# A change to a kernel

A Trainium2 kernel in raw Bass. Each change is traced through the code before it is run; then its result is given, and at the end why.

## The inputs

From the reference program:

~~~python
kernel_name = 'mk_gnn_preln_d1_gnn_r8_3833f6'
~~~

The reference program's inputs, by name, type and shape:

~~~text
x: float32 [12500, 160]
src: int32 [200000]
dst: int32 [200000]
edge_attr_4: float32 [200000, 4]
edge_attr_64: float32 [200000, 64]
node_vec1: float32 [12500, 1]
L0_gnn_lin1_ws: float32 [64, 64]
L0_gnn_lin1_wv: float32 [32, 32]
L0_gnn_fc_w1: float32 [64, 64]
L0_gnn_fc_w2: float32 [64, 224]
L0_gnn_sc_ws: float32 [64, 96]
L0_gnn_sc_wv: float32 [32, 32]
L0_gnn_lin2_ws: float32 [96, 96]
L0_gnn_lin2_wv: float32 [128, 32]
~~~

## The kernel

This version passes the check below. Parts that the changes do not touch are left out, as marked.

~~~python
import math
from contextlib import ExitStack
import concourse.bass as bass
from concourse import mybir
F32 = mybir.dt.float32
I32 = mybir.dt.int32
F32R = mybir.dt.float32r
ALU = mybir.AluOpType
ACT = mybir.ActivationFunctionType
AX = mybir.AxisListType
P = 128
NODES, EDGES, FEAT = 12500, 200000, 160
NS, NV, HID, WNUM = 64, 32, 64, 224
VEC = 3 * NV
OUTS = 96
NODE_TILES = -(-NODES // P)
NODES_PAD = NODE_TILES * P
GROUP = 7
NODE_ITERS = NODE_TILES // (2 * GROUP)
assert NODE_ITERS * 2 * GROUP == NODE_TILES
TILES_W = 3
SLOTS = 64
STEP_TILES = 2 * TILES_W
PAIRS = STEP_TILES // 2
STEPS = -(-EDGES // (STEP_TILES * P))
STEPS += STEPS % 2
ITERS = STEPS // 2
TILES = (STEPS + 1) * STEP_TILES
WINDOWS = 2 * (STEPS + 1)
ACC_COLS = NODES_PAD + SLOTS
PASSES = -(-NODES // SLOTS)
M_A, M_C, M_FZ, M_DX, M_DY, M_B, M_DZ, M_FX, M_FY, MSG = 0, 64, 160, 192, 224, 256, 320, 352, 384, 416
MSG_ROW = M_DX + 2 * (M_FY - M_DX)
W_AB, W_C, W_F, W_D = 0, 128, 160, 192
TURNED_AT = (0, 192, 96)
B_ROW = (32, 0, 64)
CROSS = ((0, 0, 2, -1), (0, 96, 1, 1), (1, 64, 0, -1), (1, 96, 2, 1), (2, 0, 1, -1), (2, 32, 0, 1))
HALF = 160
BANK = 512
WARM_UP = 5
SC_S = 1.0 / math.sqrt(64.0)
SC_V = 1.0 / math.sqrt(32.0)
LIN2 = 0.25 / math.sqrt(HID)
LIN2_S = LIN2 / math.sqrt(96.0)
LIN2_V = LIN2 / math.sqrt(128.0)
def build(nc, x, a_t, src_t, dst_t, ea_t, es_t, lin1_ws, lin1_wv, fc_w1, fc_w2, sc_ws, sc_wv,
          lin2_ws, lin2_wv, y):
    table = nc.dram_tensor("h_table", (NODES_PAD, FEAT), F32, kind="Internal").ap()
    ctx = ExitStack()
    with ctx:
        def sb(name, shape, dt=F32):
            return ctx.enter_context(nc.sbuf_tensor(name, shape, dt))
        k = dict(
            ident=sb("ident", [P, P]), iota=sb("iota", [P, SLOTS]),
            wv=sb("wv", [P, 4, OUTS]), ws=sb("ws", [P, 2, OUTS]),
            fc1=sb("fc1", [P, P]), fc2=sb("fc2", [P, 2, WNUM], F32R),
            l1s=sb("l1s", [NS, NS]), l1v=sb("l1v", [VEC, VEC]),
            scs=sb("scs", [NS, OUTS]), scv=sb("scv", [VEC, OUTS]),
            a=sb("a", [P, NODE_TILES]),
            src=sb("src_sb", [P, TILES], I32), ea=sb("ea", [P, TILES, 4]),
            rel=sb("rel", [P, TILES]),
            base=sb("base", [1, 2 + WINDOWS], I32), span=sb("span", [1, 1], I32),
            acc=sb("acc", [OUTS, 2, ACC_COLS]),
        )
        setup(nc, k, a_t, src_t, dst_t, ea_t, lin1_ws, lin1_wv, fc_w1, fc_w2, sc_ws, sc_wv,
              lin2_ws, lin2_wv)
        node_stage(nc, k, x, table)
        with ExitStack() as inner:
            bufs = edge_buffers(nc, inner)
            edge_pass(nc, k, bufs, table, es_t, "first")
            further_passes(nc, k, bufs, table, es_t)
        finish_stage(nc, k, x, y)
def setup(nc, k, a_t, src_t, dst_t, ea_t, lin1_ws, lin1_wv, fc_w1, fc_w2, sc_ws, sc_wv,
          lin2_ws, lin2_wv):
    chunks = [(c, min(P, WINDOWS - c)) for c in range(0, WINDOWS, P)]
    nch = len(chunks)
    with ExitStack() as ctx:
        def sb(name, shape, dt=F32):
            return ctx.enter_context(nc.sbuf_tensor(name, shape, dt))
        def sem(name):
            return ctx.enter_context(nc.semaphore(name))
# ... lines 82 to 90 left out
        turned = [ctx.enter_context(nc.psum_tensor(f"turned{n}", [P, nch, P], F32)) for n in range(2)]
        spread = ctx.enter_context(nc.psum_tensor("spread", [P, 2 * BANK], F32))
# ... lines 93 to 103 left out
        s_chain = sem("vector_chain")
        block = ctx.enter_context(nc.Block())
        loads = []
        @block.sync
        def _(sp):
            sp.dma_start(dst_i[:, :], dst_t).then_inc(s_dst, 16)
            sp.wait_ge(s_zero, 4)
            wv, ws = k["wv"], k["ws"]
            to = [
                (k["fc1"][0:64, 0:64], fc_w1), (k["fc1"][64:128, 64:128], fc_w1),
                (fc2_in[0:64, :], fc_w2), (fc2_in[64:128, :], fc_w2),
                (k["l1s"][:, :], lin1_ws), (k["scs"][:, :], sc_ws),
                (ws[64:128, 0, :], lin2_ws[0:64, :]),
                (ws[32:64, 0, :], lin2_ws[64:96, :]), (ws[32:64, 1, :], lin2_ws[64:96, :]),
                (ws[64:96, 1, :], lin2_ws[64:96, :]),
            ]
            for c in range(3):
                d = slice(NV * c, NV * c + NV)
                to += [(k["l1v"][d, d], lin1_wv), (k["scv"][d, d], sc_wv)]
                at = B_ROW[c]
                to += [(wv[at:at + 64, c, d], lin2_wv[0:64, :]),
                       (wv[NV + NV * c:2 * NV + NV * c, 3, d], lin2_wv[64:96, :])]
            to += [(wv[row:row + NV, c, NV * i:NV * i + NV], lin2_wv[96:128, :]) for c, row, i, _ in CROSS]
            for dst, of in to:
                sp.dma_start(dst, of).then_inc(s_w, 16)
            loads.append(len(to))
            sp.wait_ge(s_tab, 48)
        @block.scalar
        def _(act):
            act.dma_start(k["src"][:, :], src_t).then_inc(s_tab, 16)
            act.dma_start(k["ea"][:, :, :], ea_t).then_inc(s_tab, 16)
            act.dma_start(k["a"][:, :], a_t).then_inc(s_tab, 16)
        @block.gpsimd
        def _(pool):
            pool.memset(k["ident"][:, :], 0.0).then_inc(s_ident, 1)
            pool.wait_ge(s_ident, 1)
            pool.affine_select(out=k["ident"][:, :], in_=k["ident"][:, :], compare_op=ALU.not_equal,
                               fill=1.0, base=0, pattern=[[-1, P]], channel_multiplier=1)\
                .then_inc(s_ident, 1)
            pool.iota(k["iota"][:, :], pattern=[[1, SLOTS]], base=0, channel_multiplier=0,
                      allow_small_or_imprecise_dtypes=True).then_inc(s_ident, 1)
            pool.memset(ones[:, :], 1.0).then_inc(s_ident, 1)
            pool.memset(k["acc"][:, :, NODES_PAD:ACC_COLS], 0.0).then_inc(s_ident, 1)
        @block.vector
        def _(dve):
            for t in ("wv", "ws"):
                dve.memset(k[t][:, :, :], 0.0).then_inc(s_zero, 1)
            dve.memset(k["fc1"][:, :], 0.0).then_inc(s_zero, 1)
            dve.memset(k["l1v"][:, :], 0.0)
            dve.memset(k["scv"][:, :], 0.0).then_inc(s_zero, 1)
            dve.memset(ends[:, :, :], 0.0).then_inc(s_chain, 1)
            dve.wait_ge(s_dst, 16)
            dve.tensor_copy(k["rel"][:, :], dst_i[:, :]).then_inc(s_chain, 1)
            dve.wait_ge(s_chain, 2)
            by_window = k["rel"][:, :].rearrange("p (w t) -> p w t", t=TILES_W)
            dve.tensor_reduce(least[:, :], by_window, axis=AX.X, op=ALU.min).then_inc(s_ends, 1)
            dve.tensor_reduce(most[:, :], by_window, axis=AX.X, op=ALU.max).then_inc(s_ends, 1)
            dve.wait_ge(s_turned, 2)
            for n, op in ((0, ALU.min), (1, ALU.max)):
                for j, (_, m) in enumerate(chunks):
                    dve.tensor_reduce(ends[0:m, n, j:j + 1], turned[n][0:m, j, :], axis=AX.X, op=op)\
                       .then_inc(s_chain, 1)
            dve.wait_ge(s_chain, 2 + 2 * nch)
            dve.wait_ge(s_ident, 3)
            for j in range(nch):
                last = dve.tensor_scalar(diag[:, j, :], k["ident"][:, :], ends[:, 0, j:j + 1], None, ALU.mult)
                last.then_inc(s_diag, 1)
            dve.tensor_sub(ends[:, 1, :], ends[:, 1, :], ends[:, 0, :]).then_inc(s_chain, 1)
            dve.wait_ge(s_chain, 3 + 2 * nch)
            dve.tensor_reduce(width[:, 0:1], ends[:, 1, :], axis=AX.X, op=ALU.max).then_inc(s_width, 1)
            dve.wait_ge(s_spread, 1)
            dve.tensor_copy(base_all[:, :], spread[:, 0:WINDOWS]).then_inc(s_chain, 1)
            dve.memset(k["base"][:, 0:2], NODES_PAD)
            dve.wait_ge(s_chain, 4 + 2 * nch)
            dve.tensor_copy(k["base"][:, 2:2 + WINDOWS], base_all[0:1, :])
            dve.tensor_tensor(by_window, by_window,
                              base_all[:, :].unsqueeze(2).broadcast_to([P, WINDOWS, TILES_W]),
                              ALU.subtract)
            dve.wait_ge(s_wturned, 1)
            dve.tensor_reduce(width[0:1, 1:2], spread[0:1, 2 * BANK - P:2 * BANK], axis=AX.X, op=ALU.max)\
               .then_inc(s_chain, 1)
            dve.wait_ge(s_chain, 5 + 2 * nch)
            dve.tensor_copy(k["span"][:, :], width[0:1, 1:2])
            dve.wait_ge(s_w, 16 * loads[0])
            dve.tensor_scalar_mul(k["l1s"][:, :], k["l1s"][:, :], SC_S)
            dve.tensor_scalar_mul(k["l1v"][:, :], k["l1v"][:, :], SC_V)
            dve.tensor_scalar_mul(k["scs"][:, :], k["scs"][:, :], SC_S)
            dve.tensor_scalar_mul(k["scv"][:, :], k["scv"][:, :], SC_V)
            wv, ws = k["wv"], k["ws"]
            dve.tensor_scalar_mul(ws[:, :, :], ws[:, :, :], LIN2_S).then_inc(s_chain, 1)
            dve.tensor_scalar_mul(wv[:, :, :], wv[:, :, :], LIN2_V).then_inc(s_chain, 1)
            dve.wait_ge(s_chain, 7 + 2 * nch)
            dve.tensor_scalar_mul(ws[32:64, :, :], ws[32:64, :, :], 1.0 / math.sqrt(3.0))
            dve.tensor_scalar_mul(ws[64:96, 1, :], ws[64:96, 1, :], 1.0 / math.sqrt(3.0))
            for c, row, i, sign in CROSS:
                w = wv[row:row + NV, c, NV * i:NV * i + NV]
                dve.tensor_scalar_mul(w, w, sign / math.sqrt(2.0))
            dve.tensor_copy(k["fc2"][:, 0, :], fc2_in[:, :]).then_inc(s_chain, 1)
            dve.wait_ge(s_chain, 8 + 2 * nch)
            dve.tensor_sub(k["fc2"][:, 1, :], fc2_in[:, :], k["fc2"][:, 0, :].bitcast(F32))
        @block.tensor
        def _(pe):
            pe.wait_ge(s_ident, 2)
            for n, ends_of in enumerate((least, most)):
                pe.wait_ge(s_ends, n + 1)
                for j, (c, m) in enumerate(chunks):
                    last = pe.transpose(turned[n][0:m, j, :], ends_of[:, c:c + m], k["ident"][:, :])
                last.then_inc(s_turned, 1)
            pe.wait_ge(s_ident, 4)
            pe.wait_ge(s_diag, nch)
            for j, (c, m) in enumerate(chunks):
                last = pe.matmul(spread[:, c:c + m], ones[:, :], diag[:, j, 0:m], start=True, stop=True)
            last.then_inc(s_spread, 1)
            pe.wait_ge(s_width, 1)
            pe.wait_ge(s_chain, 4 + 2 * nch)
            pe.transpose(spread[0:1, 2 * BANK - P:2 * BANK], width[:, 0:1], k["ident"][:, :])\
              .then_inc(s_wturned, 1)
def warm_up(pe, k, ps):
    for _ in range(WARM_UP):
        pe.matmul(ps[:, :], k["ident"][:, :], k["rel"][:, 0:BANK], start=True, stop=True)
def node_stage(nc, k, x, table):
    TURN = 2 * GROUP
    chunks = [(0, 4), (4, 7), (7, 11), (11, 14)]
    assert chunks[-1][1] == TURN
    x_v = x.rearrange("(t p) f -> p t f", p=P)
    table_v = table.rearrange("(t p) f -> p t f", p=P)
    with ExitStack() as ctx:
        def sb(name, shape, dt=F32):
            return ctx.enter_context(nc.sbuf_tensor(name, shape, dt))
        def sem(name):
            return ctx.enter_context(nc.semaphore(name))
        def pb(name):
            return [ctx.enter_context(nc.psum_tensor(f"{name}{n}", [P, BANK], F32)) for n in range(2)]
        xin = sb("xin", [P, TURN, FEAT])
        stats = sb("stats", [P, TURN, 6])
        mv = sb("mv", [P, TURN, 2])
        std = sb("std", [P, TURN])
        rstd = sb("rstd", [P, TURN])
        warm = sb("sqrt_table_loaded", [1, 1])
        shift = sb("shift", [P, TURN])
        h = sb("h", [P, TURN, FEAT])
        hts = sb("hts", [NS, 2, P])
        htv = sb("htv", [VEC, 2, P])
        rows = sb("rows", [P, TURN, FEAT])
        ps_ts, ps_tv = pb("scalars_turned"), pb("vectors_turned")
        ps_r, ps_s = pb("node_rows"), pb("node_self")
        x_in = [sem(f"x_in{c}") for c in range(len(chunks))]
        stats_ok = sem("stats_ready")
        stats_seen = sem("stats_seen")
        mv_ok = sem("mean_var_ready")
        var_ok = sem("var_ready")
        std_ok = sem("std_ready")
        rstd_ok = sem("rstd_ready")
        shift_ok = sem("shift_ready")
        h_ok = sem("h_ready")
        turned = sem("h_turned")
        hts_ok, htv_ok = sem("hT_scalars_ready"), sem("hT_vectors_ready")
        lin_ok = sem("linear1_done")
        rows_ok = sem("rows_ready")
        self_ok = sem("self_kept")
        out_done = [sem(f"rows_out{g}") for g in range(2)]
        rows_free = [sem(f"rows_free{g}") for g in range(2)]
        block = ctx.enter_context(nc.Block())
        def turns(engine, body):
            with engine.Fori(0, NODE_ITERS - 1) as i:
                body(i, 2 * TURN)
            body(NODE_ITERS - 1, TURN)
        def load(sp, turn, c):
            lo, hi = chunks[c]
            sp.dma_start(xin[:, lo:hi, :], x_v[:, bass.ds(turn * TURN + lo, hi - lo), :]).then_inc(x_in[c], 16)
        @block.sync
        def _(sp):
            for c in range(len(chunks)):
                load(sp, 0, c)
            with sp.Fori(0, NODE_ITERS - 1) as i:
                for c in range(len(chunks)):
                    sp.wait_ge(h_ok, i * TURN + chunks[c][1])
                    load(sp, i + 1, c)
        @block.gpsimd
        def _(pool):
            def store(i, g):
                pool.wait_ge(rows_ok, i * TURN + (g + 1) * GROUP + 2)
                pool.dma_start(table_v[:, bass.ds(i * TURN + g * GROUP, GROUP), :],
                               rows[:, g * GROUP:(g + 1) * GROUP, :]).then_inc(out_done[g], 16)
            for g in range(2):
                pool.sem_inc(rows_free[g], 1)
            store(0, 0)
            with pool.Fori(0, NODE_ITERS - 1) as i:
                for g in range(2):
                    store(i + g, 1 - g)
                    pool.wait_ge(out_done[g], 16 * i + 16)
                    pool.sem_inc(rows_free[g], 1)
            store(NODE_ITERS - 1, 1)
            for g in range(2):
                pool.wait_ge(out_done[g], 16 * NODE_ITERS)
        @block.vector
        def _(dve):
            def stat(i, t):
                for c, (lo, _) in enumerate(chunks):
                    if t % TURN == lo:
                        dve.wait_ge(x_in[c], 16 * (i + t // TURN) + 16)
                dve.bn_stats(stats[:, t % TURN, :], xin[:, t % TURN, :]).then_inc(stats_ok, 1)
            def mean_var(i, t):
                dve.wait_ge(stats_ok, i * TURN + t + GROUP)
                dve.sem_inc(stats_seen, 1)
                for n in range(t, t + GROUP):
                    dve.bn_aggr(mv[:, n % TURN, :], stats[:, n % TURN, :]).then_inc(mv_ok, 1)
                grp = slice(t % TURN, t % TURN + GROUP)
                dve.wait_ge(mv_ok, i * TURN + t + GROUP)
                dve.tensor_scalar_add(std[:, grp], mv[:, grp, 1], 1e-5).then_inc(var_ok, 1)
            def normal(i, t):
                grp = slice(t % TURN, t % TURN + GROUP)
                dve.wait_ge(std_ok, 2 * i + t // GROUP + 1)
                dve.reciprocal(rstd[:, grp], std[:, grp]).then_inc(rstd_ok, 1)
                dve.wait_ge(rstd_ok, 2 * i + t // GROUP + 1)
                dve.scalar_tensor_tensor(out=shift[:, grp], in0=mv[:, grp, 0], scalar=-1.0,
                                         in1=rstd[:, grp], op0=ALU.mult, op1=ALU.mult)\
                   .then_inc(shift_ok, 1)
            def row(i, t):
                if t % GROUP == 0:
                    dve.wait_ge(rows_free[t // GROUP], i + 1)
                dve.wait_ge(lin_ok, i * TURN + t + 1)
                dve.tensor_scalar(rows[:, t, :], ps_r[t % 2][:, 0:FEAT],
                                  k["a"][:, bass.ds(i * TURN + t, 1)], None, ALU.mult)\
                   .then_inc(rows_ok, 1)
            def body(i, until):
                for t in range(TURN):
                    dve.wait_ge(turned, i * TURN + t + 1)
                    dve.tensor_copy(hts[:, t % 2, :], ps_ts[t % 2][0:NS, 0:P]).then_inc(hts_ok, 1)
                    if t:
                        row(i, t - 1)
                    half = t // GROUP * GROUP + GROUP
                    if half < until:
                        at = t % GROUP
                        for n in ((0, 1), (2, 3), (4, 5, 6))[at] if at < 3 else ():
                            stat(i, half + n)
                        if at == 3:
                            mean_var(i, half)
                        if at == 4:
                            normal(i, half)
                row(i, TURN - 1)
            dve.sem_inc(rows_ok, 2)
            for t in range(GROUP):
                stat(0, t)
            mean_var(0, 0)
            normal(0, 0)
            turns(dve, body)
        @block.scalar
        def _(act):
            def relu(i, t):
                if t % GROUP == 0:
                    act.wait_ge(shift_ok, 2 * i + t // GROUP + 1)
                n = t % TURN
                act.activation(h[:, n, :], xin[:, n, :], ACT.Relu, bias=shift[:, n:n + 1],
                               scale=rstd[:, n:n + 1]).then_inc(h_ok, 1)
            def keep(i, t):
                act.wait_ge(lin_ok, i * TURN + t + 1)
                act.activation(k["acc"][:, :, bass.ds((i * TURN + t) * P, P)],
                               ps_s[t % 2][0:OUTS, 0:2 * P].rearrange("p (a n) -> p a n", a=2),
                               ACT.Copy).then_inc(self_ok, 1)
            def root(i, t):
                grp = slice(t % TURN, t % TURN + GROUP)
                act.wait_ge(var_ok, 2 * i + t // GROUP + 1)
                act.activation(std[:, grp], std[:, grp], ACT.Sqrt).then_inc(std_ok, 1)
            def body(i, until):
                act.activation(warm[:, :], k["ident"][0:1, 0:1], ACT.Sqrt)
                for t in range(TURN):
                    act.wait_ge(turned, i * TURN + t + 1)
                    act.activation(htv[:, t % 2, :], ps_tv[t % 2][0:VEC, 0:P], ACT.Copy).then_inc(htv_ok, 1)
                    if t + 2 < until:
                        relu(i, t + 2)
                    if t:
                        keep(i, t - 1)
                    half = t // GROUP * GROUP + GROUP
                    if half < until and t % GROUP == 3:
                        root(i, half)
                keep(i, TURN - 1)
            act.sem_inc(self_ok, 2)
            root(0, 0)
            relu(0, 0)
            relu(0, 1)
            turns(act, body)
        @block.tensor
        def _(pe):
            def turn(i, t):
                pe.wait_ge(h_ok, i * TURN + t + 1)
                pe.transpose(ps_tv[t % 2][0:VEC, 0:P], h[:, t % TURN, NS:FEAT], k["ident"][:, :])
                pe.transpose(ps_ts[t % 2][0:NS, 0:P], h[:, t % TURN, 0:NS], k["ident"][:, :])\
                  .then_inc(turned, 1)
            def body(i, until):
                for t in range(TURN):
                    if t + 1 < until:
                        turn(i, t + 1)
                    hs, hv = hts[:, t % 2, :], htv[:, t % 2, :]
                    pe.wait_ge(rows_ok, i * TURN + t + 1)
                    pe.wait_ge(hts_ok, i * TURN + t + 1)
                    pe.matmul(ps_r[t % 2][:, 0:NS], hs, k["l1s"][:, :], start=True, stop=True)
                    pe.wait_ge(htv_ok, i * TURN + t + 1)
                    pe.matmul(ps_r[t % 2][:, NS:FEAT], hv, k["l1v"][:, :], start=True, stop=True)
                    pe.wait_ge(self_ok, i * TURN + t + 1)
                    pe.matmul(ps_s[t % 2][0:OUTS, 0:P], k["scv"][:, :], hv, start=True, stop=True)
                    pe.matmul(ps_s[t % 2][0:OUTS, P:2 * P], k["scs"][:, :], hs, start=True, stop=True)\
                      .then_inc(lin_ok, 1)
            warm_up(pe, k, ps_r[0])
            turn(0, 0)
            turns(pe, body)
def edge_buffers(nc, ctx):
    def sb(name, shape, dt=F32):
        return ctx.enter_context(nc.sbuf_tensor(name, shape, dt))
    def pb(name, banks=1):
        return ctx.enter_context(nc.psum_tensor(name, [P, banks * BANK], F32))
    def sem(name):
        return ctx.enter_context(nc.semaphore(name))
# ... lines 417 to 443 left out
EDGE_SEMS = ("zeroed", "est_in", "idx_ok", "gathers_begun", "rows_in", "hid_mm", "hid_ok",
             "split_ok", "w_mm", "hot_ok", "s_ok", "s_act_ok", "msg_ok", "sum_mm", "sum_ok", "turn_mm", "turn_ok", "out_mm", "out_added")
def edge_pass(nc, k, b, table, es_t, name):
    with ExitStack() as ctx:
        block = ctx.enter_context(nc.Block(name=f"edges_{name}"))
        def load_scalars(sp, step, u):
            sp.dma_start(b["est"][:, u, :], es_t[bass.ds(step, 1), :, :].rearrange("s p e -> p (s e)"))\
              .then_inc(b["est_in"][u], 16)
        @block.sync
        def _(sp):
            for u in range(2):
                load_scalars(sp, u, u)
            with sp.Fori(0, ITERS - 1) as i:
                for u in range(2):
                    sp.wait_ge(b["hid_mm"], 2 * i + u + 1)
                    load_scalars(sp, 2 * i + 2 + u, u)
            sp.wait_ge(b["hid_mm"], STEPS - 1)
            load_scalars(sp, STEPS, 0)
            sp.wait_ge(b["est_in"][0], 16 * (ITERS + 1))
        @block.gpsimd
        def _(pool):
            pool.memset(b["zeros"][:, :], 0.0).then_inc(b["zeroed"], 1)
            def gather(step, u, nth):
                pool.tensor_copy(b["idx"][:, u, :], k["src"][:, bass.ds(step * STEP_TILES, STEP_TILES)])\
                    .then_inc(b["idx_ok"], 1)
                pool.wait_ge(b["idx_ok"], nth)
                pool.sem_inc(b["gathers_begun"], 1)
                for t in range(STEP_TILES):
                    pool.indirect_dma_start(
                        b["rows"][:, u, t, :], None, table[:, :],
                        bass.IndirectOffsetOnAxis(ap=b["idx"][:, u, t:t + 1], axis=0))\
                        .then_inc(b["rows_in"][u], 16)
            for u in range(2):
                gather(u, u, u + 1)
            with pool.Fori(0, ITERS - 1) as i:
                for u in range(2):
                    pool.wait_ge(b["msg_ok"], (2 * i + u) * PAIRS + PAIRS)
                    gather(2 * i + 2 + u, u, 2 * i + u + 3)
            for u in range(2):
                pool.wait_ge(b["rows_in"][u], ITERS * 16 * STEP_TILES)
        @block.scalar
        def _(act):
            def hidden(u, n):
                act.wait_ge(b["hid_mm"], n)
                scale = 1.0 / math.sqrt(64.0)
                ps = b["hid_ps"][:, 0:PAIRS * P]
                act.activation(b["hid2"][0:64, u, 0, :], ps[0:64, :], ACT.Silu, scale=scale)
                act.activation(b["hid2"][64:128, u, 1, :], ps[64:128, :], ACT.Silu, scale=scale)
                act.activation(b["hid"][:, u, :], ps, ACT.Silu, scale=scale).then_inc(b["hid_ok"], 1)
            def copy_sums(half, window):
                act.wait_ge(b["sum_mm"], window + 1)
                act.activation(b["sums"][:, half, :], b["sum_ps"][half][:, 0:2 * HALF], ACT.Copy)\
                   .then_inc(b["sum_ok"], 1)
            def copy_turned(half, flush):
                act.wait_ge(b["turn_mm"], flush)
                act.activation(b["turned"][:, half, :, :],
                               b["turn_ps"][:, 0:3 * P].rearrange("p (a n) -> p a n", a=3), ACT.Copy)\
                   .then_inc(b["turn_ok"], 1)
            def weigh(step, u):
                act.wait_ge(b["hot_ok"], step + 1)
                for t in range(STEP_TILES - 2, STEP_TILES):
                    for c in range(4):
                        last = act.activation(
                            b["s"][:, u, t, c, :], b["hot"][:, t, :], ACT.Copy,
                            scale=k["ea"][:, bass.ds(step * STEP_TILES + t, 1), c])
                last.then_inc(b["s_act_ok"], 1)
            act.wait_ge(b["zeroed"], 1)
            act.activation(b["turned"][:, 0, :, :],
                           b["zeros"][:, :].rearrange("p (a n) -> p a n", a=3), ACT.Copy)\
               .then_inc(b["turn_ok"], 1)
            act.activation(b["sums"][:, 1, :], b["zeros"][:, 0:2 * HALF], ACT.Copy)\
               .then_inc(b["sum_ok"], 1)
            hidden(0, 1)
            weigh(0, 0)
            with act.Fori(0, ITERS) as i:
                for u in range(2):
                    step = 2 * i + u
                    hidden(1 - u, step + 2)
                    copy_turned(1, 2 * step + 1)
                    copy_sums(0, 2 * step)
                    weigh(step + 1, 1 - u)
                    copy_turned(0, 2 * step + 2)
                    copy_sums(1, 2 * step + 1)
            copy_turned(1, 2 * STEPS + 1)
        @block.vector
        def _(dve):
            def onehots(step):
                dve.tensor_tensor(
                    b["hot"][:, :, :],
                    k["iota"][:, :].unsqueeze(1).broadcast_to([P, STEP_TILES, SLOTS]),
                    k["rel"][:, bass.ds(step * STEP_TILES, STEP_TILES)].unsqueeze(2)
                    .broadcast_to([P, STEP_TILES, SLOTS]), ALU.is_equal).then_inc(b["hot_ok"], 1)
            def weigh(step, u, p):
                dve.wait_ge(b["hot_ok"], step + 1)
                dve.tensor_tensor(
                    b["s"][:, u, 2 * p:2 * p + 2, :, :],
                    b["hot"][:, 2 * p:2 * p + 2, :].unsqueeze(2).broadcast_to([P, 2, 4, SLOTS]),
                    k["ea"][:, bass.ds(step * STEP_TILES + 2 * p, 2), :].unsqueeze(3)
                    .broadcast_to([P, 2, 4, SLOTS]), ALU.mult).then_inc(b["s_ok"], 1)
            def messages(u, p, pair):
                dve.wait_ge(b["w_mm"], pair + 1)
# ... lines 545 to 547 left out
                def blocks(v, at, count, stride, width):
                    near = v[:, :, at // stride * stride:at // stride * stride + count * stride]
                    off = at % stride
                    return near.rearrange("p t (k c) -> p t k c", k=count)[:, :, :, off:off + width]
# ... lines 552 to 562 left out
            def split(u, nth):
                dve.wait_ge(b["hid_ok"], nth)
                for t, first, second in ((0, slice(0, 64), slice(64, 128)), (1, slice(64, 128), slice(0, 64))):
                    last = dve.tensor_sub(b["hid2"][second, u, t, :], b["hid"][first, u, :],
                                          b["hid2"][first, u, t, :].bitcast(F32))
                last.then_inc(b["split_ok"], 1)
            def add(half, base):
                a = k["acc"][:, :, bass.ds(base, SLOTS)]
                out = b["out_ps"][0:OUTS, 0:2 * P].rearrange("p (a n) -> p a n", a=2)
                dve.tensor_tensor(a, a, out[:, :, half * SLOTS:(half + 1) * SLOTS], ALU.add)\
                   .then_inc(b["out_added"], 1)
            def bases(first, n):
                return nc.values_load_multi_w_load_instructions(
                    k["base"][0:1, bass.ds(first, n)], engines=(mybir.EngineType.DVE,), min_val=0,
                    max_val=NODES_PAD, skip_runtime_bounds_check_because="least dst, or the pad")[1]
# ... lines 578 to 607 left out
        def _(pe):
            def hidden(u, nth):
                pe.wait_ge(b["est_in"][u], 16 * nth)
                pe.matmul(b["hid_ps"][:, 0:PAIRS * P], k["fc1"][:, :], b["est"][:, u, :],
                          start=True, stop=True).then_inc(b["hid_mm"], 1)
            def weights(u, p):
                for t in range(2):
                    for part in range(2):
                        last = pe.matmul(b["w_ps"][p][:, t * WNUM:(t + 1) * WNUM],
                                         b["hid2"][:, u, t, p * P:(p + 1) * P], k["fc2"][:, part, :],
                                         start=part == 0, stop=part == 1)
                last.then_inc(b["w_mm"], 1)
            def sum_tile(u, t):
                first, end = t % TILES_W == 0, t % TILES_W == TILES_W - 1
                ps = b["sum_ps"][t // TILES_W]
                m = b["msg"][:, t // 2, t % 2, :]
                s0, sx, sy, sz = (b["s"][:, u, t, c, :] for c in range(4))
                dx_fy = m[:, M_DX:].rearrange("p (k c) -> p k c", k=2)[:, :, 0:NV]
                lo, hi = ps[0:64, :], ps[64:128, :]
                for out, lhs, rhs, start, stop in (
                    (lo[:, HALF:2 * HALF], s0, m[:, M_A:M_A + HALF], first, end),
                    (hi[:, HALF:2 * HALF], sz, m[:, M_FZ:M_FZ + HALF], first, end),
                    (lo[:, 0:HALF], sx, m[:, M_DY:M_DY + HALF], False, end),
                    (hi[:, 0:3 * NV], sy, m[:, M_B:M_B + 3 * NV], False, end),
                    (hi[:, 3 * NV:HALF], sy, dx_fy, False, end),
                ):
                    last = pe.matmul(out, lhs, rhs, start=start, stop=stop, skip_group_check=True)
                return last
            def turn(half):
                sums = b["sums"][:, half, :]
                for n, c in enumerate(TURNED_AT):
                    last = pe.transpose(b["turn_ps"][:, n * P:(n + 1) * P], sums[:, c:c + P], k["ident"][:, :])
                last.then_inc(b["turn_mm"], 1)
            def linear2():
                def piece(n, half):
                    return b["turned"][:, :, n, half * SLOTS:(half + 1) * SLOTS]
                out = b["out_ps"][0:OUTS, :]
                wv, ws = k["wv"], k["ws"]
                vec = [(wv[:, 0, :], piece(0, 0)), (wv[:, 1, :], piece(0, 1)),
                       (wv[:, 3, :], piece(1, 0)), (wv[:, 2, :], piece(1, 1))]
                sca = [(ws[:, 0, :], piece(2, 0)), (ws[:, 1, :], piece(2, 1))]
                for n, (w, r) in enumerate(vec):
                    pe.matmul(out[:, 0:P], w, r, start=n == 0, stop=n == len(vec) - 1)
                for n, (w, r) in enumerate(sca):
                    last = pe.matmul(out[:, P:2 * P], w, r, start=n == 0, stop=n == len(sca) - 1)
                last.then_inc(b["out_mm"], 1)
            hidden(0, 1)
            pe.wait_ge(b["split_ok"], 1)
            weights(0, 0)
            weights(0, 1)
            with pe.Fori(0, ITERS) as i:
                for u in range(2):
                    step = 2 * i + u
# ... lines 661 to 664 left out
                    pe.wait_ge(b["sum_ok"], 2 * step + 1)
                    turn(1)
                    sum_tile(u, 1)
                    weights(u, 2)
# ... lines 669 to 678 left out
                    pe.wait_ge(b["sum_ok"], 2 * step + 2)
                    turn(0)
                    sum_tile(u, 5).then_inc(b["sum_mm"], 1)
                    weights(1 - u, 1)
            pe.wait_ge(b["turn_ok"], 2 * STEPS + 1)
            pe.wait_ge(b["sum_ok"], 2 * STEPS + 1)
            turn(1)
            pe.wait_ge(b["turn_ok"], 2 * STEPS + 2)
            pe.wait_ge(b["out_added"], 2 * STEPS)
            linear2()
def further_passes(nc, k, b, table, es_t):
    def widest():
        return nc.values_load(k["span"][0:1, 0:1], min_val=0, max_val=NODES - 1,
                              skip_runtime_bounds_check_because="a difference of two dst")
    with nc.If(widest() >= SLOTS):
        with nc.Fori(1, PASSES):
            with nc.If(widest() >= SLOTS):
                nc.all_engine_barrier()
                with ExitStack() as ctx:
                    block = ctx.enter_context(nc.Block(name="move_windows"))
                    @block.vector
                    def _(dve):
                        dve.tensor_scalar_add(k["rel"][:, :], k["rel"][:, :], -float(SLOTS))
                        dve.tensor_scalar_add(k["span"][:, :], k["span"][:, :], -float(SLOTS))
                        dve.tensor_scalar(k["base"][:, :], k["base"][:, :], float(SLOTS), float(NODES_PAD),
                                          ALU.add, ALU.min)
                    @block.gpsimd
                    def _(pool):
                        for s in b["rows_in"]:
                            pool.dma_reset(range(s.num, s.num + 1))
                        for name in EDGE_SEMS:
                            sems = b[name] if isinstance(b[name], list) else [b[name]]
                            for s in sems:
                                pool.sem_clear(s)
                edge_pass(nc, k, b, table, es_t, "further")
def finish_stage(nc, k, x, y):
    TURN = 2 * GROUP
    x_v = x.rearrange("(t p) f -> p t f", p=P)
    y_v = y.rearrange("(t p) f -> p t f", p=P)
    with ExitStack() as ctx:
        def sb(name, shape, dt=F32):
            return ctx.enter_context(nc.sbuf_tensor(name, shape, dt))
        def sem(name):
            return ctx.enter_context(nc.semaphore(name))
        xin = sb("x_again", [P, TURN, FEAT])
        part = sb("acc_part", [OUTS, 2, 2, P])
        sig = sb("sigmoid", [P, 2, OUTS])
        gated = sb("gated", [P, 2, FEAT])
        out = sb("out_rows", [P, TURN, FEAT])
        ps = [ctx.enter_context(nc.psum_tensor(f"pre_ps{n}", [P, BANK], F32)) for n in range(2)]
        x_in = [sem(f"x_again_in{g}") for g in range(2)]
        part_ok = sem("part_ready")
        pre_ok = sem("pre_ready")
        sig_ok = sem("sigmoid_ready")
        gated_ok = sem("gated_ready")
        rows_ok = sem("out_rows_ready")
        out_done = [sem(f"out_done{g}") for g in range(2)]
        block = ctx.enter_context(nc.Block())
        def load(sp, turn, g):
            sp.dma_start(xin[:, g * GROUP:(g + 1) * GROUP, :],
                         x_v[:, bass.ds(turn * TURN + g * GROUP, GROUP), :]).then_inc(x_in[g], 16)
        @block.sync
        def _(sp):
            for g in range(2):
                load(sp, 0, g)
            with sp.Fori(0, NODE_ITERS - 1) as i:
                for g in range(2):
                    sp.wait_ge(rows_ok, i * TURN + (g + 1) * GROUP)
                    load(sp, i + 1, g)
        @block.gpsimd
        def _(pool):
            with pool.Fori(0, NODE_ITERS) as i:
                for g in range(2):
                    pool.wait_ge(rows_ok, i * TURN + (g + 1) * GROUP)
                    pool.dma_start(y_v[:, bass.ds(i * TURN + g * GROUP, GROUP), :],
                                   out[:, g * GROUP:(g + 1) * GROUP, :]).then_inc(out_done[g], 16)
            for g in range(2):
                pool.wait_ge(out_done[g], 16 * NODE_ITERS)
        @block.scalar
        def _(act):
            with act.Fori(0, NODE_ITERS) as i:
                def part_of(t):
                    act.activation(part[:, t % 2, :, :], k["acc"][:, :, bass.ds((i * TURN + t) * P, P)],
                                   ACT.Copy).then_inc(part_ok, 1)
                part_of(0)
                for t in range(TURN):
                    if t + 1 < TURN:
                        if t >= 1:
                            act.wait_ge(pre_ok, i * TURN + t)
                        part_of(t + 1)
                    act.wait_ge(pre_ok, i * TURN + t + 1)
                    if t >= 2:
                        act.wait_ge(gated_ok, i * TURN + t - 1)
                    act.activation(sig[:, t % 2, :], ps[t % 2][:, OUTS:2 * OUTS], ACT.Sigmoid,
                                   scale=k["a"][:, bass.ds(i * TURN + t, 1)]).then_inc(sig_ok, 1)
                act.wait_ge(gated_ok, i * TURN + TURN)
        @block.tensor
        def _(pe):
            with pe.Fori(0, NODE_ITERS) as i:
                for t in range(TURN):
                    pe.wait_ge(part_ok, i * TURN + t + 1)
                    if t >= 2:
                        pe.wait_ge(gated_ok, i * TURN + t - 1)
                    for n in range(2):
                        last = pe.transpose(ps[t % 2][:, n * OUTS:(n + 1) * OUTS], part[:, t % 2, n, :],
                                            k["ident"][0:OUTS, 0:OUTS])
                    last.then_inc(pre_ok, 1)
                pe.wait_ge(gated_ok, i * TURN + TURN)
        @block.vector
        def _(dve):
            with dve.Fori(0, NODE_ITERS) as i:
                for t in range(TURN):
                    if t % GROUP == 0:
                        dve.wait_ge(x_in[t // GROUP], 16 * i + 16)
                    a = k["a"][:, bass.ds(i * TURN + t, 1)]
                    dve.wait_ge(sig_ok, i * TURN + t + 1)
                    dve.scalar_tensor_tensor(out=gated[:, t % 2, 0:NS], in0=ps[t % 2][:, OUTS:OUTS + NS],
                                             scalar=a, in1=sig[:, t % 2, 0:NS], op0=ALU.mult, op1=ALU.mult)
                    dve.scalar_tensor_tensor(
                        out=gated[:, t % 2, NS:FEAT].rearrange("p (i c) -> p i c", i=3),
                        in0=ps[t % 2][:, 0:VEC].rearrange("p (i c) -> p i c", i=3), scalar=a,
                        in1=sig[:, t % 2, NS:OUTS].unsqueeze(1).broadcast_to([P, 3, NV]),
                        op0=ALU.mult, op1=ALU.mult).then_inc(gated_ok, 1)
                    dve.wait_ge(gated_ok, i * TURN + t + 1)
                    dve.tensor_add(out[:, t, :], gated[:, t % 2, :], xin[:, t, :]).then_inc(rows_ok, 1)
                dve.wait_ge(out_done[0], 16 * i + 16)
                dve.wait_ge(out_done[1], 16 * i + 16)
def kernel(x, src, dst, edge_attr_4, edge_attr_64, node_vec1, L0_gnn_lin1_ws, L0_gnn_lin1_wv,
           L0_gnn_fc_w1, L0_gnn_fc_w2, L0_gnn_sc_ws, L0_gnn_sc_wv, L0_gnn_lin2_ws, L0_gnn_lin2_wv):
    import numpy as np
    import concourse.bacc as bacc
    from concourse.bass_utils import run_bass_kernel_spmd
    x = np.asarray(x)
    nodes = np.zeros((NODES_PAD, FEAT), np.float32)
    nodes[:NODES, :NS] = x[:, :NS]
    nodes[:NODES, NS:] = x[:, NS:].reshape(NODES, NV, 3).transpose(0, 2, 1).reshape(NODES, VEC)
    attr = np.zeros((NODES_PAD,), np.float32)
    attr[:NODES] = np.asarray(node_vec1)[:, 0]
    more = TILES * P - EDGES
    tiled = lambda v: np.ascontiguousarray(v.reshape(TILES, P).T)
    scalars = np.zeros((STEPS + 1, PAIRS, 2, P, NS), np.float32)
    scalars.reshape(-1, NS)[:EDGES] = np.asarray(edge_attr_64)
    ea = np.pad(np.asarray(edge_attr_4), ((0, more), (0, 0)))
    arrays = dict(
        x=nodes, node_attr=np.ascontiguousarray(attr.reshape(NODE_TILES, P).T),
        src=tiled(np.pad(np.asarray(src), (0, more))),
        dst=tiled(np.pad(np.asarray(dst), (0, more), mode="edge")),
        edge_attr=np.ascontiguousarray(ea.reshape(TILES, P, 4).transpose(1, 0, 2)),
        edge_scalars=np.ascontiguousarray(scalars.transpose(0, 2, 4, 1, 3).reshape(STEPS + 1, P, PAIRS * P)),
        lin1_ws=L0_gnn_lin1_ws, lin1_wv=L0_gnn_lin1_wv, fc_w1=L0_gnn_fc_w1, fc_w2=L0_gnn_fc_w2,
        sc_ws=L0_gnn_sc_ws, sc_wv=L0_gnn_sc_wv, lin2_ws=L0_gnn_lin2_ws, lin2_wv=L0_gnn_lin2_wv)
    arrays = {f"in_{n}": np.ascontiguousarray(v) for n, v in arrays.items()}
    nc = bacc.Bacc("TRN2", target_bir_lowering=False, num_devices=1)
    args = [nc.dram_tensor(n, v.shape, mybir.dt.from_np(v.dtype), kind="ExternalInput").ap()
            for n, v in arrays.items()]
    args.append(nc.dram_tensor("y", (NODES_PAD, FEAT), F32, kind="ExternalOutput").ap())
    build(nc, *args)
    got = np.asarray(run_bass_kernel_spmd(nc, [arrays], core_ids=[0]).results[0]["y"])[:NODES]
    out = np.empty((NODES, FEAT), np.float32)
    out[:, :NS] = got[:, :NS]
    out[:, NS:] = got[:, NS:].reshape(NODES, 3, NV).transpose(0, 2, 1).reshape(NODES, VEC)
    return out
~~~

## The check

Each version is built for the chip and then run in the instruction-level simulator with its race detector on. The run must end, and the outputs must be finite and agree with the reference within bounds. A version can fail by a data race, a semaphore race, a deadlock, NaN or inf, wrong values, a read of memory that it has not written, or a refusal by the build. The simulator fills memory that was never written with NaN and refuses most reads of bytes that still belong to an earlier tile. The race detector takes semaphore waits and drains, with what follows from them, as order. Queue order serves between TensorE's matmuls and transposes, except in the row-tile case below; on another engine it does not order a compute instruction's write after an earlier compute instruction's read, whatever the distance. It also counts as data races, when nothing orders them, two engines on one PSUM bank and 32-partition quadrant, reads included; two matmuls from different row tiles of one tiling mode into one bank and quadrant; and two Pool instructions in which different Q7 cores both read or both write the same 16 partitions, the cores being counted from each operand's start partition. A wait on an engine's compute instruction covers its earlier compute instructions. Most reads of SBUF or PSUM bytes last written under another tensor's name are refused, padding included.

## Change 1, to the kernel above

~~~diff
--- before.py
+++ after.py
@@ -18,6 +18,7 @@
 GROUP = 7
 NODE_ITERS = NODE_TILES // (2 * GROUP)
 assert NODE_ITERS * 2 * GROUP == NODE_TILES
+LOADS = ((0, 4), (4, 7), (7, 11), (11, 14))
 TILES_W = 3
 SLOTS = 64
 STEP_TILES = 2 * TILES_W
@@ -223,8 +224,6 @@
         pe.matmul(ps[:, :], k["ident"][:, :], k["rel"][:, 0:BANK], start=True, stop=True)
 def node_stage(nc, k, x, table):
     TURN = 2 * GROUP
-    chunks = [(0, 4), (4, 7), (7, 11), (11, 14)]
-    assert chunks[-1][1] == TURN
     x_v = x.rearrange("(t p) f -> p t f", p=P)
     table_v = table.rearrange("(t p) f -> p t f", p=P)
     with ExitStack() as ctx:
@@ -247,7 +246,7 @@
         rows = sb("rows", [P, TURN, FEAT])
         ps_ts, ps_tv = pb("scalars_turned"), pb("vectors_turned")
         ps_r, ps_s = pb("node_rows"), pb("node_self")
-        x_in = [sem(f"x_in{c}") for c in range(len(chunks))]
+        x_in = [sem(f"x_in{c}") for c in range(len(LOADS))]
         stats_ok = sem("stats_ready")
         stats_seen = sem("stats_seen")
         mv_ok = sem("mean_var_ready")
@@ -269,15 +268,15 @@
                 body(i, 2 * TURN)
             body(NODE_ITERS - 1, TURN)
         def load(sp, turn, c):
-            lo, hi = chunks[c]
+            lo, hi = LOADS[c]
             sp.dma_start(xin[:, lo:hi, :], x_v[:, bass.ds(turn * TURN + lo, hi - lo), :]).then_inc(x_in[c], 16)
         @block.sync
         def _(sp):
-            for c in range(len(chunks)):
+            for c in range(len(LOADS)):
                 load(sp, 0, c)
             with sp.Fori(0, NODE_ITERS - 1) as i:
-                for c in range(len(chunks)):
-                    sp.wait_ge(h_ok, i * TURN + chunks[c][1])
+                for c in range(len(LOADS)):
+                    sp.wait_ge(h_ok, i * TURN + LOADS[c][1])
                     load(sp, i + 1, c)
         @block.gpsimd
         def _(pool):
@@ -299,7 +298,7 @@
         @block.vector
         def _(dve):
             def stat(i, t):
-                for c, (lo, _) in enumerate(chunks):
+                for c, (lo, _) in enumerate(LOADS):
                     if t % TURN == lo:
                         dve.wait_ge(x_in[c], 16 * (i + t // TURN) + 16)
                 dve.bn_stats(stats[:, t % TURN, :], xin[:, t % TURN, :]).then_inc(stats_ok, 1)
@@ -721,88 +720,102 @@
         def sem(name):
             return ctx.enter_context(nc.semaphore(name))
         xin = sb("x_again", [P, TURN, FEAT])
-        part = sb("acc_part", [OUTS, 2, 2, P])
-        sig = sb("sigmoid", [P, 2, OUTS])
-        gated = sb("gated", [P, 2, FEAT])
+        part = sb("acc_part", [OUTS, GROUP, 2, P])
+        sig = sb("sigmoid", [P, GROUP, OUTS])
         out = sb("out_rows", [P, TURN, FEAT])
-        ps = [ctx.enter_context(nc.psum_tensor(f"pre_ps{n}", [P, BANK], F32)) for n in range(2)]
-        x_in = [sem(f"x_again_in{g}") for g in range(2)]
+        ps = [ctx.enter_context(nc.psum_tensor(f"pre_ps{n}", [P, BANK], F32)) for n in range(GROUP)]
+        x_in = [sem(f"x_again_in{c}") for c in range(len(LOADS))]
         part_ok = sem("part_ready")
         pre_ok = sem("pre_ready")
         sig_ok = sem("sigmoid_ready")
         gated_ok = sem("gated_ready")
         rows_ok = sem("out_rows_ready")
         out_done = [sem(f"out_done{g}") for g in range(2)]
+        rows_free = [sem(f"out_rows_free{g}") for g in range(2)]
         block = ctx.enter_context(nc.Block())
-        def load(sp, turn, g):
-            sp.dma_start(xin[:, g * GROUP:(g + 1) * GROUP, :],
-                         x_v[:, bass.ds(turn * TURN + g * GROUP, GROUP), :]).then_inc(x_in[g], 16)
+        def load(sp, turn, c):
+            lo, hi = LOADS[c]
+            sp.dma_start(xin[:, lo:hi, :], x_v[:, bass.ds(turn * TURN + lo, hi - lo), :]).then_inc(x_in[c], 16)
         @block.sync
         def _(sp):
-            for g in range(2):
-                load(sp, 0, g)
+            for c in range(len(LOADS)):
+                load(sp, 0, c)
             with sp.Fori(0, NODE_ITERS - 1) as i:
-                for g in range(2):
-                    sp.wait_ge(rows_ok, i * TURN + (g + 1) * GROUP)
-                    load(sp, i + 1, g)
+                for c, (_, hi) in enumerate(LOADS):
+                    sp.wait_ge(rows_ok, i * TURN + hi)
+                    load(sp, i + 1, c)
         @block.gpsimd
         def _(pool):
-            with pool.Fori(0, NODE_ITERS) as i:
+            def store(i, g):
+                pool.wait_ge(rows_ok, i * TURN + (g + 1) * GROUP)
+                pool.dma_start(y_v[:, bass.ds(i * TURN + g * GROUP, GROUP), :],
+                               out[:, g * GROUP:(g + 1) * GROUP, :]).then_inc(out_done[g], 16)
+            for g in range(2):
+                pool.sem_inc(rows_free[g], 1)
+            store(0, 0)
+            with pool.Fori(0, NODE_ITERS - 1) as i:
                 for g in range(2):
-                    pool.wait_ge(rows_ok, i * TURN + (g + 1) * GROUP)
-                    pool.dma_start(y_v[:, bass.ds(i * TURN + g * GROUP, GROUP), :],
-                                   out[:, g * GROUP:(g + 1) * GROUP, :]).then_inc(out_done[g], 16)
+                    store(i + g, 1 - g)
+                    pool.wait_ge(out_done[g], 16 * i + 16)
+                    pool.sem_inc(rows_free[g], 1)
+            store(NODE_ITERS - 1, 1)
             for g in range(2):
                 pool.wait_ge(out_done[g], 16 * NODE_ITERS)
         @block.scalar
         def _(act):
-            with act.Fori(0, NODE_ITERS) as i:
-                def part_of(t):
-                    act.activation(part[:, t % 2, :, :], k["acc"][:, :, bass.ds((i * TURN + t) * P, P)],
-                                   ACT.Copy).then_inc(part_ok, 1)
-                part_of(0)
+            def part_of(i, t):
+                act.activation(part[:, t % GROUP, :, :], k["acc"][:, :, bass.ds((i * TURN + t) * P, P)],
+                               ACT.Copy).then_inc(part_ok, 1)
+            def body(i, until):
                 for t in range(TURN):
-                    if t + 1 < TURN:
-                        if t >= 1:
-                            act.wait_ge(pre_ok, i * TURN + t)
-                        part_of(t + 1)
                     act.wait_ge(pre_ok, i * TURN + t + 1)
-                    if t >= 2:
-                        act.wait_ge(gated_ok, i * TURN + t - 1)
-                    act.activation(sig[:, t % 2, :], ps[t % 2][:, OUTS:2 * OUTS], ACT.Sigmoid,
+                    act.activation(sig[:, t % GROUP, :], ps[t % GROUP][:, OUTS:2 * OUTS], ACT.Sigmoid,
                                    scale=k["a"][:, bass.ds(i * TURN + t, 1)]).then_inc(sig_ok, 1)
-                act.wait_ge(gated_ok, i * TURN + TURN)
+                    if t + 3 < until:
+                        part_of(i, t + 3)
+            for t in range(3):
+                part_of(0, t)
+            with act.Fori(0, NODE_ITERS - 1) as i:
+                body(i, 2 * TURN)
+            body(NODE_ITERS - 1, TURN)
         @block.tensor
         def _(pe):
             with pe.Fori(0, NODE_ITERS) as i:
                 for t in range(TURN):
                     pe.wait_ge(part_ok, i * TURN + t + 1)
-                    if t >= 2:
-                        pe.wait_ge(gated_ok, i * TURN + t - 1)
+                    pe.wait_ge(gated_ok, i * TURN + t + 1)
                     for n in range(2):
-                        last = pe.transpose(ps[t % 2][:, n * OUTS:(n + 1) * OUTS], part[:, t % 2, n, :],
-                                            k["ident"][0:OUTS, 0:OUTS])
+                        last = pe.transpose(ps[t % GROUP][:, n * OUTS:(n + 1) * OUTS],
+                                            part[:, t % GROUP, n, :], k["ident"][0:OUTS, 0:OUTS])
                     last.then_inc(pre_ok, 1)
-                pe.wait_ge(gated_ok, i * TURN + TURN)
         @block.vector
         def _(dve):
+            def gate(i, t):
+                if t % GROUP == 0:
+                    dve.wait_ge(rows_free[t // GROUP], i + 1)
+                a = k["a"][:, bass.ds(i * TURN + t, 1)]
+                n = t % GROUP
+                dve.wait_ge(sig_ok, i * TURN + t + 1)
+                dve.scalar_tensor_tensor(out=out[:, t, 0:NS], in0=ps[n][:, OUTS:OUTS + NS],
+                                         scalar=a, in1=sig[:, n, 0:NS], op0=ALU.mult, op1=ALU.mult)
+                dve.scalar_tensor_tensor(
+                    out=out[:, t, NS:FEAT].rearrange("p (i c) -> p i c", i=3),
+                    in0=ps[n][:, 0:VEC].rearrange("p (i c) -> p i c", i=3), scalar=a,
+                    in1=sig[:, n, NS:OUTS].unsqueeze(1).broadcast_to([P, 3, NV]),
+                    op0=ALU.mult, op1=ALU.mult).then_inc(gated_ok, 1)
+            def add_x(i, t):
+                for c, (lo, _) in enumerate(LOADS):
+                    if t == lo:
+                        dve.wait_ge(x_in[c], 16 * i + 16)
+                dve.wait_ge(gated_ok, i * TURN + t + 1 + GROUP)
+                dve.tensor_add(out[:, t, :], out[:, t, :], xin[:, t, :]).then_inc(rows_ok, 1)
+            dve.sem_inc(gated_ok, GROUP)
             with dve.Fori(0, NODE_ITERS) as i:
                 for t in range(TURN):
-                    if t % GROUP == 0:
-                        dve.wait_ge(x_in[t // GROUP], 16 * i + 16)
-                    a = k["a"][:, bass.ds(i * TURN + t, 1)]
-                    dve.wait_ge(sig_ok, i * TURN + t + 1)
-                    dve.scalar_tensor_tensor(out=gated[:, t % 2, 0:NS], in0=ps[t % 2][:, OUTS:OUTS + NS],
-                                             scalar=a, in1=sig[:, t % 2, 0:NS], op0=ALU.mult, op1=ALU.mult)
-                    dve.scalar_tensor_tensor(
-                        out=gated[:, t % 2, NS:FEAT].rearrange("p (i c) -> p i c", i=3),
-                        in0=ps[t % 2][:, 0:VEC].rearrange("p (i c) -> p i c", i=3), scalar=a,
-                        in1=sig[:, t % 2, NS:OUTS].unsqueeze(1).broadcast_to([P, 3, NV]),
-                        op0=ALU.mult, op1=ALU.mult).then_inc(gated_ok, 1)
-                    dve.wait_ge(gated_ok, i * TURN + t + 1)
-                    dve.tensor_add(out[:, t, :], gated[:, t % 2, :], xin[:, t, :]).then_inc(rows_ok, 1)
-                dve.wait_ge(out_done[0], 16 * i + 16)
-                dve.wait_ge(out_done[1], 16 * i + 16)
+                    gate(i, t)
+                    if t:
+                        add_x(i, t - 1)
+                add_x(i, TURN - 1)
 def kernel(x, src, dst, edge_attr_4, edge_attr_64, node_vec1, L0_gnn_lin1_ws, L0_gnn_lin1_wv,
            L0_gnn_fc_w1, L0_gnn_fc_w2, L0_gnn_sc_ws, L0_gnn_sc_wv, L0_gnn_lin2_ws, L0_gnn_lin2_wv):
     import numpy as np
~~~

### Trace

1. The hunks in order.
- New constant `LOADS = ((0, 4), (4, 7), (7, 11), (11, 14))`.
- `node_stage` drops its own `chunks` and the assert. `x_in`, `load`, the sync loop and `stat` use `LOADS`.
- `finish_stage` buffers: `part` and `sig` grow from 2 to 7 slots, `gated` goes, and `ps` goes from 2 to 7 banks. `x_in` has 4 semaphores, and `rows_free[0..1]` is new.
- sync: four loads per turn, each waiting on `rows_ok`.
- gpsimd: `store(i, g)`, staggered, with `sem_inc` on `rows_free`.
- scalar: `part_of` runs three tiles ahead, and the `gated_ok` waits go.
- tensor: waits `gated_ok` at `i * TURN + t + 1`, and the end-of-turn wait goes.
- vector: `gate` writes `out` directly, `add_x` adds `xin` in place one tile later, `gated_ok` gets an initial 7, and the `out_done` waits go.

2. `node_stage`: `LOADS` holds the same four pairs as the old `chunks`. `LOADS[c][1]` gives 4, 7, 11 and 14 as before, so nothing differs at run time.

3. Space. Sizes are in bytes per partition.
- `part` is 7·2·128·4 = 7168, `sig` is 7·96·4 = 2688, and `xin` and `out` are 8960 each, 27776 together.
- Of the `k` tensors, `acc` is 100864, `src` 6312, `ea` 25248 and `rel` 6312 (TILES = 1578). The small ones add about 9.3 KB.
- The whole is near 176 KB, under the roughly 208 KiB usable that the Trainium skill's SBUF page states.
- In PSUM, seven one-bank tensors fit eight banks, since the edge stage's stack has closed by then.

4. Does `part` get overwritten while TensorE reads it? At tile t, ScalarE waits `pre_ok` ≥ i·14+t+1 and then writes tile t+3, slot (t+3)%7. That slot's former tile is t−4, whose transposes precede those of tile t, which the wait covers. The first trip starts with tiles 0, 1, 2. A middle trip runs to t+3 = 16, tile 2 of the next turn, and 14 is a multiple of 7, so slots line up. The last trip stops at tile 13. Closed.

5. Do `ps` and `sig` lose their protection with the removed waits? TensorE waits `gated_ok` ≥ i·14+t+1. With the initial 7, tiles 0 to 6 pass at once. Tile 7 needs 8, which is `gate(0,0)` finished. That gate waited for `sig_ok` of tile 0, so ScalarE has finished reading that bank, and VectorE has too. ScalarE's rewrite of `sig[0]` at tile 7 waits `pre_ok` ≥ 8, which follows the same TensorE wait. `gate` waits `sig_ok` before it reads bank n, so the two readers do not share a bank at once. Closed.

6. Is the in-place add ordered after the gate? `add_x(i, t)` waits `gated_ok` ≥ i·14+t+8. `gate(i, t)` makes it 7 + i·14 + t + 1, the same number, and the wait also covers the gate's first instruction. The operands are all SBUF fp32 from partition 0. The order is sound.

7. The `xin` reloads: `load(i+1, c)` waits `rows_ok` ≥ i·14+hi, which is the add of tile hi−1. `add_x` waits `x_in[c]` at t == lo for 16i+16, with one load in flight per semaphore. Closed.

8. Do the stores release `out` in time? First trip:
- Pool sets `rows_free` to 1 and 1, so `gate(0,0)` and `gate(0,7)` pass.
- `store(0, 0)` waits `rows_ok` ≥ 7, reached after `add_x(0,6)`, which runs after `gate(0,7)`. That gate is free to run.
- Pool loop i = 0, g = 0: `store(0, 1)` waits `rows_ok` ≥ 14, reached by `add_x(0,13)`. Then `out_done[0]` ≥ 16 and `rows_free[0]` = 2.
- VectorE turn 1: `gate(1,0)` waits `rows_free[0]` ≥ 2 and passes.

9. Continue with Pool at i = 0, g = 1. `store(i + g, 1 - g)` is `store(1, 0)`, whose line `pool.wait_ge(rows_ok, i * TURN + (g + 1) * GROUP)` needs 14 + 7 = 21. Only after that store does Pool reach `pool.wait_ge(out_done[g], 16 * i + 16)` and `pool.sem_inc(rows_free[g], 1)` for g = 1. Until then `rows_free[1]` stays 1.

10. VectorE in turn 1 runs `gate(i, t)` and then `add_x(i, t - 1)`. At t = 6 it does `gate(1,6)` and `add_x(1,5)`, so `rows_ok` is 14 + 6 = 20. At t = 7 it enters `gate(1,7)` first: `t % GROUP == 0`, so it waits `rows_free[1]` ≥ 2. `add_x(1,6)`, which would make `rows_ok` 21, stands behind that wait in the same stream.

11. Can anything else break the ring? `rows_ok` has no starting amount here and is raised only by `add_x`. `rows_free[1]` is raised only by Pool. Pool holds at 21 with `rows_ok` at 20, and VectorE holds at 2 with `rows_free[1]` at 1. In `node_stage` the same store order works because `row(i, 6)` itself raises `rows_ok` before `row(i, 7)` waits. There, `rows_ok` also begins at 2 and the store adds 2, so the count is consistent. The one-tile delay of `add_x` is what closes the ring here. SP, TensorE and ScalarE then stall as well, since `gated_ok` stops.

12. Weighing: space, slots, banks and the in-place add hold up. The cycle between `gate(1,7)` and `store(1, 0)` is met in the second of seven turns whatever the timing, and no earlier access was found unordered. The forecast is a hang.

Verdict before the run: it deadlocks (chance of passing: 2 in 100).

### Result

The version deadlocked.

~~~text
DeadlockException: Deadlock detected!
simulate(): machine quiescent with 9 timeline(s) still parked — deadlock:
  Core 0: PL waits for DVE, DVE waits for PL.
  The program has branches, so an instruction said to be still to come may never run.
  Core 0: PL is stuck at I-3825 (FusedRegOps, just before kernel.py:751): out_rows_ready (Sem163) is 20 and must be >= 21. DVE I-3502 (TensorTensor, kernel.py:811) adds 1 on each pass of its loop, and DVE is stuck in that loop at I-3570; 13 more instructions would add to it.
  Core 0: DVE is stuck at I-3570 (EventSemaphore, just before kernel.py:799): out_rows_free1 (Sem167) is 1 and must be >= 2. PL I-3094 (EventSemaphore, just before kernel.py:751) would add 1, but comes 2 instructions after I-3825, where PL is stuck.
  Core 0: SP is stuck at I-3818 (FusedRegOps, just before kernel.py:738): out_rows_ready (Sem163) is 20 and must be >= 21. DVE I-3502 (TensorTensor, kernel.py:811) adds 1 on each pass of its loop, and DVE is stuck in that loop at I-3570; 13 more instructions would add to it.
  Core 0: PE is stuck at I-3381 (Matmult, kernel.py:788): gated_ready (Sem162) is 28 and must be >= 29. DVE I-3484 (TensorScalarPtr, kernel.py:801) adds 1 on each pass of its loop, and DVE is stuck in that loop at I-3570; 13 more instructions would add to it.
  Core 0: ACT is stuck at I-3827 (FusedRegOps, just before kernel.py:772): pre_ready (Sem160) is 28 and must be >= 29. PE I-3382 (M
~~~

## Trying a fix

Steps 9 to 11 found this ring: PL holds with Sem163 at 20, needing 21 for `store(1, 0)`; DVE holds with Sem167 at 1, needing 2 in `gate(1,7)`. Pool must release `rows_free[g]` before its next store; that keeps the delayed add. The printed message is cut inside ACT's entry.

~~~diff
--- before.py
+++ after.py
@@ -756,7 +756,7 @@
             with pool.Fori(0, NODE_ITERS - 1) as i:
                 for g in range(2):
-                    store(i + g, 1 - g)
                     pool.wait_ge(out_done[g], 16 * i + 16)
                     pool.sem_inc(rows_free[g], 1)
+                    store(i + g, 1 - g)
             store(NODE_ITERS - 1, 1)
             for g in range(2):
~~~

Each `out_done[g]` wait names a store already issued: `store(i, 0)` in the preceding step, `store(i, 1)` at g = 0. Thus `rows_free[1]` reaches i + 2 before Pool waits for `add_x(i+1,6)`, and `gate(i+1,7)` can pass. Each release still follows its own store's completion, with one store per semaphore in flight. No count or space total changes. The remaining risk is a race or wrong value in later turns that the hang hid. Chance of passing: 93 in 100.

The patched version passed the check.

The pass confirms that releasing `rows_free[g]` ahead of the next store breaks the ring with the delayed add kept; the patched version was not run on a chip. It cures the fault. It gives up the overlap of one group's store with the next one's: Pool now waits for the earlier store before it issues the later one, except for the last two. "In the preceding step" is, for i = 0, `store(0, 0)` in front of the loop.

## Why change 1 failed

A release that the producer needs before it can reach a count must not stand behind a wait for that count in the consumer's stream. The rule comes from the semaphore counts in the code. Before the change Pool released nothing: VectorE itself waited for `out_done` after each turn's adds.

A chip would hang too (not run): the counts hold on any schedule, and the Trainium skill's hang page lists unsatisfiable semaphore waits as a cause.

The trace in hindsight. The forecast was right, and steps 9 and 10 decided it. Step 11 is false in "SP, TensorE and ScalarE then stall as well, since `gated_ok` stops": SP never waits on `gated_ok`; it is held at `rows_ok` ≥ 14 + 7 = 21 for the second load of its second loop trip. TensorE does stop on it, at 28 against 29 (7 + 21 gates), and ScalarE follows through `pre_ok`. Step 11's comparison with `node_stage` holds. The hang left the closures of steps 4 to 7 untested beyond the second turn; the patched version ran all seven turns with those lines unchanged and passed. Step 3's total does not rest on left-out lines.

To carry over. When a consumer delays one group's release until after the next group's store, check that the count the store needs is reached before the producer's wait for that release.
